# A change to a kernel

A Trainium2 kernel in Tile for eight cores. Each change is traced through the code before it is run; then its result is given, and at the end why.

## The reference

~~~python
import numpy as np
import jax
import jax.numpy as jnp
def _softmax(x, axis=-1):
    return jax.nn.softmax(x, axis=axis)
def _gelu(x):
    return jax.nn.gelu(x, approximate=True)
def _silu(x):
    return jax.nn.silu(x)
def _sigmoid(x):
    return jax.nn.sigmoid(x)
def _layernorm(x, axis=-1, eps=1e-5):
    m = jnp.mean(x, axis=axis, keepdims=True)
    v = jnp.var(x, axis=axis, keepdims=True)
    return (x - m) / jnp.sqrt(v + eps)
def _scatter_add(tgt, idx, src, axis=0):
    return tgt.at[idx].add(src)
def _segment_sum(src, seg, n):
    return jax.ops.segment_sum(src, seg, n)
kernel_name = 'mk_conv_preact_d1_conv_nchw256_d2cb5a'
def setup_float32(seed: int = 0):
    np.random.seed(seed)
    _w = jnp.asarray
    def _rec_inputs():
        import jax
        import jax.numpy as jnp
        _gk = jax.random.key(0)
        x = -0.0003957 + 1 * jax.random.normal(jax.random.fold_in(_gk, 1), (16, 256, 56, 56), jnp.float32)
        return x
    x = _rec_inputs()
    def _L0_conv_setup():
        import jax, jax.numpy as jnp
        import numpy as np
        DIM, K, B, H, W = (256, 7, 16, 56, 56)
        EPS = 1e-05
        def _conv(x, w, pad, groups=1):
            return jax.lax.conv_general_dilated(x, w, window_strides=(1, 1), padding=[(pad, pad), (pad, pad)], dimension_numbers=('NCHW', 'OIHW', 'NCHW'), feature_group_count=groups)
        def _bn(x, g, b, m, v):
            scale = g / jnp.sqrt(v + EPS)
            bias = b - m * scale
            return x * scale[None, :, None, None] + bias[None, :, None, None]
        def _silu(x):
            return x * jax.nn.sigmoid(x)
        key = jax.random.key(0)
        ks = jax.random.split(key, 12)
        f = lambda k_, shp, s=0.05: jax.random.normal(k_, shp, jnp.float32) * s
        d = {'x': jax.random.normal(ks[0], (B, DIM, H, W), jnp.float32), 'w3': f(ks[1], (DIM, DIM, 3, 3)), 'g1': 1.0 + f(ks[2], (DIM,)), 'b1': f(ks[3], (DIM,)), 'm1': f(ks[4], (DIM,)), 'v1': jax.random.uniform(ks[4], (DIM,), jnp.float32) + 0.5, 'w1': f(ks[5], (DIM, DIM, 1, 1)), 'g2': 1.0 + f(ks[6], (DIM,)), 'b2': f(ks[7], (DIM,)), 'm2': f(ks[8], (DIM,)), 'v2': jax.random.uniform(ks[8], (DIM,), jnp.float32) + 0.5, 'dw7': f(ks[9], (DIM, 1, 7, 7)), 'dwk': f(ks[10], (DIM, 1, K, K)), 'g3': 1.0 + f(ks[11], (DIM,)), 'b3': f(ks[11], (DIM,)), 'm3': f(ks[11], (DIM,)), 'v3': jax.random.uniform(ks[11], (DIM,), jnp.float32) + 0.5}
        return d
    _L0_conv_all = _L0_conv_setup()
    _L0_conv_in = {k: v for k, v in _L0_conv_all.items() if k in ('w3', 'g1', 'b1', 'm1', 'v1', 'w1', 'g2', 'b2', 'm2', 'v2', 'dw7', 'dwk', 'g3', 'b3', 'm3', 'v3', )}
    del _L0_conv_all
    return {
        "x": x,
        "L0_conv_w3": _L0_conv_in["w3"],
        "L0_conv_g1": _L0_conv_in["g1"],
        "L0_conv_b1": _L0_conv_in["b1"],
        "L0_conv_m1": _L0_conv_in["m1"],
        "L0_conv_v1": _L0_conv_in["v1"],
        "L0_conv_w1": _L0_conv_in["w1"],
        "L0_conv_g2": _L0_conv_in["g2"],
        "L0_conv_b2": _L0_conv_in["b2"],
        "L0_conv_m2": _L0_conv_in["m2"],
        "L0_conv_v2": _L0_conv_in["v2"],
        "L0_conv_dw7": _L0_conv_in["dw7"],
        "L0_conv_dwk": _L0_conv_in["dwk"],
        "L0_conv_g3": _L0_conv_in["g3"],
        "L0_conv_b3": _L0_conv_in["b3"],
        "L0_conv_m3": _L0_conv_in["m3"],
        "L0_conv_v3": _L0_conv_in["v3"],
    }
def reference_float32(x, L0_conv_w3, L0_conv_g1, L0_conv_b1, L0_conv_m1, L0_conv_v1, L0_conv_w1, L0_conv_g2, L0_conv_b2, L0_conv_m2, L0_conv_v2, L0_conv_dw7, L0_conv_dwk, L0_conv_g3, L0_conv_b3, L0_conv_m3, L0_conv_v3):
    import jax
    import jax.numpy as jnp
    def _L0_conv_ref(x, w3, g1, b1, m1, v1, w1, g2, b2, m2, v2, dw7, dwk, g3, b3, m3, v3):
        import jax, jax.numpy as jnp
        import numpy as np
        DIM, K, B, H, W = (256, 7, 16, 56, 56)
        EPS = 1e-05
        def _conv(x, w, pad, groups=1):
            return jax.lax.conv_general_dilated(x, w, window_strides=(1, 1), padding=[(pad, pad), (pad, pad)], dimension_numbers=('NCHW', 'OIHW', 'NCHW'), feature_group_count=groups)
        def _bn(x, g, b, m, v):
            scale = g / jnp.sqrt(v + EPS)
            bias = b - m * scale
            return x * scale[None, :, None, None] + bias[None, :, None, None]
        def _silu(x):
            return x * jax.nn.sigmoid(x)
        rep = _silu(_bn(_conv(x, w3, 1), g1, b1, m1, v1) + _bn(_conv(x, w1, 0), g2, b2, m2, v2))
        y = rep + _conv(x, dw7, 3, groups=DIM) + _conv(x, dwk, K // 2, groups=DIM)
        return _silu(_bn(y, g3, b3, m3, v3))
    def _gn(v, G=32, eps=1e-5):
        B_, C_, H_, W_ = v.shape
        g = v.reshape(B_, G, C_ // G, H_, W_)
        m = jnp.mean(g, axis=(2, 3, 4), keepdims=True)
        s = jnp.var(g, axis=(2, 3, 4), keepdims=True)
        return ((g - m) / jnp.sqrt(s + eps)).reshape(v.shape)
    def _ln_c(v, eps=1e-6):
        m = jnp.mean(v, axis=1, keepdims=True)
        s = jnp.var(v, axis=1, keepdims=True)
        return (v - m) / jnp.sqrt(s + eps)
    def _ln_t(v, eps=1e-5):
        m = jnp.mean(v, axis=-1, keepdims=True)
        s = jnp.var(v, axis=-1, keepdims=True)
        return (v - m) / jnp.sqrt(s + eps)
    def _to_tokens(v):
        B_, C_, H_, W_ = v.shape
        return v.reshape(B_, C_, H_ * W_).transpose(0, 2, 1)
    def _from_tokens(t, like):
        B_, C_, H_, W_ = like.shape
        return t.transpose(0, 2, 1).reshape(B_, C_, H_, W_)
    x = x + _L0_conv_ref(_gn(x), L0_conv_w3, L0_conv_g1, L0_conv_b1, L0_conv_m1, L0_conv_v1, L0_conv_w1, L0_conv_g2, L0_conv_b2, L0_conv_m2, L0_conv_v2, L0_conv_dw7, L0_conv_dwk, L0_conv_g3, L0_conv_b3, L0_conv_m3, L0_conv_v3)
    return x
_drawn_inputs = setup_float32
def setup_float32(seed=0):
    import zlib
    import numpy as np
    out = dict(_drawn_inputs(seed))
    spreads = {}
    factors = {'L0_conv_b1': 3.752,
     'L0_conv_m1': 3.216,
     'L0_conv_g2': 3.666,
     'L0_conv_b2': 3.26,
     'L0_conv_m2': 3.269,
     'L0_conv_b3': 3.17,
     'L0_conv_m3': 3.018}
    for name, (base, spread) in spreads.items():
        noise = np.random.default_rng([zlib.crc32(name.encode()), seed]).standard_normal(out[name].shape)
        drawn = base * np.exp(spread * noise) if base else spread * noise
        out[name] = jnp.asarray(drawn.astype(out[name].dtype))
    for name, factor in factors.items():
        out[name] = (out[name] * factor).astype(out[name].dtype)
    return out
def setup_inputs():
    return {k: jnp.asarray(v).astype(jnp.bfloat16) for k, v in setup_float32(0).items()}
def reference(**inputs):
    out = reference_float32(**{k: v.astype(jnp.float32) for k, v in inputs.items()})
    return jax.tree.map(lambda v: v.astype(jnp.bfloat16), out)
~~~

## The kernel

This version passes the check below.

~~~python
import concourse.tile as tile
from concourse import mybir, bass
from concourse.libnrt import PhysicalAddress
from concourse.masks import make_identity
from concourse.replica_groups import get_dma_mask_from_physical, logical_to_physical_core_id
BF = mybir.dt.bfloat16
F32 = mybir.dt.float32
ET = mybir.EngineType
AF = mybir.ActivationFunctionType
ALU = mybir.AluOpType
HW = 3136
W = 56
RPC = 8
CH = RPC * W
NCH = 7
PW = 62
PR = 63
BR = 60
PAR = ["g1", "b1", "m1", "v1", "g2", "b2", "m2", "v2", "g3", "b3", "m3", "v3"]
def input_shard_spec():
    return {"x": (("core_a", "core_b", "hbm"), None, None, None)}
def arm_route(arm):
    rank = arm.logical % 8
    lead = (arm.logical - rank) % 128
    pd = logical_to_physical_core_id(lead, arm.node_id_4, trn_type="TRN2")
    return rank, PhysicalAddress.from_phys(pd), get_dma_mask_from_physical(arm.pa.phys, pd)
def kernel(tc, ins, outs):
    nc = tc.nc
    out = outs[0]
    x = ins["x"]
    p_ = {k[len("L0_conv_"):]: v for k, v in ins.items() if k.startswith("L0_conv_")}
    outv = out.rearrange("n c h w -> n c (h w)")
    xv = x.rearrange("n (b p) h w -> p n b (h w)", p=128)
    units = [(i, b) for i in range(2) for b in range(2)]
    NP = len(units) * NCH
    gat = [nc.dram_tensor(f"gat{k}", [8, 128, CH], BF, kind="Internal") for k in range(NP)]
    with tc.sbuf_pool(name="const", bufs=1) as cp, \
            tc.sbuf_pool(name="big", bufs=1) as bp, \
            tc.sbuf_pool(name="rep", bufs=2) as rp, \
            tc.sbuf_pool(name="bsets", bufs=2) as bs, \
            tc.sbuf_pool(name="work", bufs=4) as wp, \
            tc.psum_pool(name="psd", bufs=3) as psd, \
            tc.psum_pool(name="psw", bufs=3) as psw, \
            tc.psum_pool(name="pst", bufs=2) as pst:
        xt = {}
        for i, b in units:
            xt[i, b] = bp.tile([128, HW], BF, name=f"xt{i}{b}")
        w3r, w1r = [], []
        for i, b in units[:2]:
            nc.sync.dma_start(out=xt[i, b][:], in_=xv[:, i, b, :])
        for m in range(2):
            t = bp.tile([128, 2304], BF, name=f"w3r{m}")
            nc.scalar.dma_start(out=t[:], in_=p_["w3"][m * 128:(m + 1) * 128].rearrange("o i kh kw -> o (i kh kw)"))
            w3r.append(t)
            t = bp.tile([128, 256], BF, name=f"w1r{m}")
            nc.scalar.dma_start(out=t[:], in_=p_["w1"][m * 128:(m + 1) * 128].rearrange("o i kh kw -> o (i kh kw)"))
            w1r.append(t)
        par = cp.tile([128, 12, 2], BF, name="par")
        for n, k in enumerate(PAR):
            nc.gpsimd.dma_start(out=par[:, n, :], in_=p_[k].rearrange("(b p) -> p b", p=128))
        ka = cp.tile([128, 8, 56], BF, name="ka")
        kb_ = cp.tile([128, 8, 56], BF, name="kb")
        nc.vector.memset(ka[:], 0.0)
        nc.vector.memset(kb_[:], 0.0)
        for r in range(4):
            for t, k in ((ka, "dw7"), (kb_, "dwk")):
                src = p_[k].rearrange("(s c) o kh kw -> c s (o kh kw)", c=32)
                nc.sync.dma_start(out=t[32 * r:32 * r + 32, :, 0:49 - 7 * r], in_=src[:, :, 7 * r:49])
        for i, b in units[2:]:
            nc.sync.dma_start(out=xt[i, b][:], in_=xv[:, i, b, :])
        ident = cp.tile([128, 128], BF, name="ident")
        make_identity(nc, ident[:])
        G = cp.tile([128, 128], F32, name="G")
        nc.gpsimd.memset(G[:], 0.125)
        g3d = G[:].rearrange("p (a c) -> p a c", c=8)
        nc.gpsimd.affine_select(out=g3d, in_=g3d, compare_op=ALU.is_ge, fill=0.0, base=0,
                                pattern=[[-8, 16], [0, 8]], channel_multiplier=1)
        nc.gpsimd.affine_select(out=g3d, in_=g3d, compare_op=ALU.is_ge, fill=0.0, base=7,
                                pattern=[[8, 16], [0, 8]], channel_multiplier=-1)
        mh = cp.tile([128, 8], F32, name="mh")
        nc.gpsimd.memset(mh[:], -0.5)
        mask32 = cp.tile([128, 32], BF, name="mask32")
        nc.vector.tensor_add(out=mask32[:], in0=ident[:, 0:32], in1=ident[:, 32:64])
        nc.vector.tensor_add(out=mask32[:], in0=mask32[:], in1=ident[:, 64:96])
        nc.vector.tensor_add(out=mask32[:], in0=mask32[:], in1=ident[:, 96:128])
        pf = cp.tile([128, 12, 2], F32, name="pf")
        nc.vector.tensor_copy(out=pf[:], in_=par[:])
        p4 = pf[:].rearrange("p (n q) b -> p n q b", q=4)
        ve = cp.tile([128, 3, 2], F32, name="ve")
        nc.vector.tensor_scalar(out=ve[:], in0=p4[:, :, 3, :], scalar1=1e-5, scalar2=None, op0=ALU.add)
        rs = cp.tile([128, 3, 2], F32, name="rs")
        nc.gpsimd.tensor_tensor(out=rs[:], in0=ve[:], in1=mh[:, 0:6].rearrange("p (a b) -> p a b", b=2), op=ALU.pow)
        sc = cp.tile([128, 3, 2], F32, name="sc")
        nc.vector.tensor_mul(out=sc[:], in0=rs[:], in1=p4[:, :, 0, :])
        bi = cp.tile([128, 3, 2], F32, name="bi")
        nc.vector.tensor_mul(out=bi[:], in0=sc[:], in1=p4[:, :, 2, :])
        nc.vector.tensor_sub(out=bi[:], in0=p4[:, :, 1, :], in1=bi[:])
        b12 = cp.tile([128, 2], F32, name="b12")
        nc.vector.tensor_add(out=b12[:], in0=bi[:, 0, :], in1=bi[:, 1, :])
        xn = {}
        for i, b in units:
            xn[i, b] = bp.tile([128, PR, PW], BF, name=f"xn{i}{b}")
            t = xn[i, b]
            nc.gpsimd.memset(t[:, 0:3, :], 0.0)
            nc.gpsimd.memset(t[:, 59:PR, :], 0.0)
            nc.gpsimd.memset(t[:, 3:59, 0:3], 0.0)
            nc.gpsimd.memset(t[:, 3:59, 59:62], 0.0)
        def norm(i, b):
            st = wp.tile([128, 7, 6], F32, name="st")
            for c in range(7):
                nc.vector.bn_stats(out=st[:, c, :], in_=xt[i, b][:, c * CH:(c + 1) * CH])
            mv = wp.tile([128, 2], F32, name="mv")
            nc.vector.bn_aggr(out=mv[:], in_=st[:])
            ex = wp.tile([128, 2], F32, name="ex")
            nc.vector.tensor_copy(out=ex[:, 0:1], in_=mv[:, 0:1])
            nc.vector.scalar_tensor_tensor(out=ex[:, 1:2], in0=mv[:, 0:1], scalar=mv[:, 0:1], in1=mv[:, 1:2],
                                           op0=ALU.mult, op1=ALU.add)
            ps = pst.tile([128, 512], F32, name="tp")
            nc.tensor.matmul(ps[:, 0:2], lhsT=G[:], rhs=ex[:], start=True, stop=True)
            gm = wp.tile([128, 2], F32, name="gm")
            nc.vector.tensor_copy(out=gm[:], in_=ps[:, 0:2])
            vg = wp.tile([128, 1], F32, name="vg")
            nc.vector.tensor_mul(out=vg[:], in0=gm[:, 0:1], in1=gm[:, 0:1])
            nc.vector.tensor_scalar(out=vg[:], in0=vg[:], scalar1=gm[:, 1:2], scalar2=-1.0, op0=ALU.subtract, op1=ALU.mult)
            nc.vector.tensor_scalar(out=vg[:], in0=vg[:], scalar1=0.0, scalar2=1e-5, op0=ALU.max, op1=ALU.add)
            rstd = wp.tile([128, 1], F32, name="rstd")
            nc.gpsimd.tensor_tensor(out=rstd[:], in0=vg[:], in1=mh[:, 0:1], op=ALU.pow)
            nc.vector.tensor_scalar(out=xn[i, b][:, 3:59, 3:59],
                                    in0=xt[i, b][:].rearrange("p (h w) -> p h w", w=W),
                                    scalar1=gm[:, 0:1], scalar2=rstd[:], op0=ALU.subtract, op1=ALU.mult)
        wT = cp.tile([128, 2, 2, 9, 128], BF, name="wT")
        def dense_weights(m):
            ws = bp.tile([128, 2304], BF, name=f"ws{m}")
            nc.vector.tensor_scalar(out=ws[:], in0=w3r[m][:], scalar1=sc[:, 0, m:m + 1], scalar2=None, op0=ALU.mult)
            t1 = wp.tile([128, 256], F32, name="t1")
            nc.vector.tensor_scalar(out=t1[:], in0=w1r[m][:], scalar1=sc[:, 1, m:m + 1], scalar2=None, op0=ALU.mult)
            v3 = w3r[m][:].rearrange("p (i t) -> p i t", t=9)
            s3 = ws[:].rearrange("p (i t) -> p i t", t=9)
            nc.vector.scalar_tensor_tensor(out=s3[:, :, 4], in0=v3[:, :, 4], scalar=sc[:, 0, m:m + 1], in1=t1[:],
                                           op0=ALU.mult, op1=ALU.add)
            for kb in range(2):
                for t0 in range(0, 9, 5):
                    n = min(5, 9 - t0)
                    ps = pst.tile([128, 1024], BF, name="tp")
                    for t in range(n):
                        nc.tensor.transpose(ps[:, t * 128:(t + 1) * 128], s3[:, kb * 128:(kb + 1) * 128, t0 + t], ident[:])
                    nc.scalar.copy(out=wT[:, kb, m, t0:t0 + n, :].rearrange("p t o -> p (t o)"), in_=ps[:, 0:n * 128])
        kw = cp.tile([128, 8, 56], BF, name="kw")
        wD = cp.tile([128, 16, 7, 32], BF, name="wD")
        def dw_weights():
            nc.gpsimd.tensor_add(out=kw[:], in0=ka[:], in1=kb_[:])
            src = kw[:].rearrange("p s (g t) -> p (s g) t", g=2)[:, :, 0:7]
            nc.vector.tensor_mul(out=wD[:], in0=src.unsqueeze(3).to_broadcast([128, 16, 7, 32]),
                                 in1=mask32[:].unsqueeze(1).unsqueeze(1).to_broadcast([128, 16, 7, 32]))
        norm(0, 0)
        dense_weights(0)
        norm(0, 1)
        dense_weights(1)
        dw_weights()
        norm(1, 0)
        norm(1, 1)
        sets = {}
        def make_sets(i, b):
            t = bs.tile([128, 4, BR, PW], BF, name="bset")
            for r in range(4):
                for j in range(4):
                    n = min(BR, PR - r)
                    nc.sync.dma_start(out=t[32 * r:32 * r + 32, j, 0:n, :], in_=xn[i, b][32 * j:32 * j + 32, r:r + n, :])
            sets[i, b] = t
        groups = [list(range(8))]
        with tc.collective(replica_groups=groups, shared_outs=[g[:] for g in gat], sems=NP) as cc:
            for u, (i, b) in enumerate(units):
                make_sets(i, b)
                rep = rp.tile([128, HW], BF, name="rep")
                for c in range(NCH):
                    ps = psd.tile([128, CH], F32, name="psd")
                    n = 0
                    for kb in range(2):
                        for kh in range(3):
                            for kw_ in range(3):
                                nc.tensor.matmul(ps[:], lhsT=wT[:, kb, b, kh * 3 + kw_, :],
                                                 rhs=xn[i, kb][:, c * RPC + 2 + kh:c * RPC + 2 + kh + RPC, 2 + kw_:2 + kw_ + W],
                                                 start=n == 0, stop=n == 17)
                                n += 1
                    nc.scalar.activation(out=rep[:, c * CH:(c + 1) * CH], in_=ps[:], func=AF.Silu, bias=b12[:, b:b + 1], scale=1.0)
                bt = sets[i, b]
                for c in range(NCH):
                    ps = psw.tile([128, CH], F32, name="psw")
                    for p in range(14):
                        g, d = divmod(p, 7)
                        for j in range(4):
                            nc.tensor.matmul(ps[32 * j:32 * j + 32, :], lhsT=wD[:, (b * 4 + j) * 2 + g, d, :],
                                             rhs=bt[:, j, c * RPC + 4 * g:c * RPC + 4 * g + RPC, d:d + W],
                                             start=p == 0, stop=p == 13, tile_position=(0, 32 * j))
                    cs = slice(c * CH, (c + 1) * CH)
                    t = wp.tile([128, CH], F32, name="t")
                    nc.vector.tensor_add(out=t[:], in0=ps[:], in1=rep[:, cs])
                    y = wp.tile([128, CH], BF, name="y")
                    nc.scalar.activation(out=y[:], in_=t[:], func=AF.Silu, bias=bi[:, 2, b:b + 1], scale=sc[:, 2, b:b + 1])
                    nc.vector.tensor_add(out=xt[i, b][:, cs], in0=xt[i, b][:, cs], in1=y[:])
                for arm in tc.SwitchCoreId([ET.Pool], n=256):
                    rank, tpa, mask = arm_route(arm)
                    if rank == 0 and u == 0:
                        cc.wait_entry_barrier(synchronizes=[g[:] for g in gat])
                    for c in range(NCH):
                        k = u * NCH + c
                        if rank == 0:
                            cc.wait_inc(cc.sems[k], 3 * 16 + 4 * 8, acquire=[gat[k][:]])
                        else:
                            cc.remote_dma(gat[k][rank], xt[i, b][:, c * CH:(c + 1) * CH], remote_sem=cc.sems[k],
                                          pid=tpa.pnc, routing_id=tpa.rid, dma_engine_mask=mask)
                for arm in tc.SwitchCoreId([ET.SP], n=256):
                    if arm.logical % 8 == 0:
                        for c in range(NCH):
                            cs = slice(c * CH, (c + 1) * CH)
                            bsl = slice(b * 128, (b + 1) * 128)
                            nc.sync.dma_start(out=outv[i, bsl, cs], in_=xt[i, b][:, cs])
                            nc.sync.dma_start(out=outv[2 + i:16:2, bsl, cs], in_=gat[u * NCH + c][1:8])
~~~

## The check

Each version is built for the chip and then run in the instruction-level simulator with its race detector on. The run must end, and the outputs must be finite and agree with the reference within bounds. A version can fail by a data race, a semaphore race, a deadlock, NaN or inf, wrong values, a read of memory that it has not written, or a refusal by the build. The simulator fills memory that was never written with NaN and refuses most reads of bytes that still belong to an earlier tile. Tile gives a tile its slot at its first write; tiles of one tag take their slots in the order in which the code first writes them, while other ready work may be reordered; a deadlock over slots is found when the kernel is built.

## Change 1, to the kernel above

~~~diff
--- before.py
+++ after.py
@@ -5,18 +5,18 @@
 from concourse.replica_groups import get_dma_mask_from_physical, logical_to_physical_core_id
 BF = mybir.dt.bfloat16
 F32 = mybir.dt.float32
+HF = mybir.dt.float16
 ET = mybir.EngineType
 AF = mybir.ActivationFunctionType
 ALU = mybir.AluOpType
 HW = 3136
 W = 56
-RPC = 8
-CH = RPC * W
-NCH = 7
 PW = 62
-PR = 63
-BR = 60
+NB = 7
+BW = NB * W
+CHUNKS = [(0, 2), (2, 2), (4, 2), (6, 1)]
 PAR = ["g1", "b1", "m1", "v1", "g2", "b2", "m2", "v2", "g3", "b3", "m3", "v3"]
+GI = [[3, -2, -2, 1, 1, 0], [0, -2, 2, 2, -2, 0], [0, -2, -2, 4, 4, 12]]
 def input_shard_spec():
     return {"x": (("core_a", "core_b", "hbm"), None, None, None)}
 def arm_route(arm):
@@ -32,44 +32,45 @@
     outv = out.rearrange("n c h w -> n c (h w)")
     xv = x.rearrange("n (b p) h w -> p n b (h w)", p=128)
     units = [(i, b) for i in range(2) for b in range(2)]
-    NP = len(units) * NCH
-    gat = [nc.dram_tensor(f"gat{k}", [8, 128, CH], BF, kind="Internal") for k in range(NP)]
+    NC = len(CHUNKS)
+    NP = len(units) * NC
+    gat = [nc.dram_tensor(f"gat{k}", [8, 128, CHUNKS[k % NC][1] * 8 * W], BF, kind="Internal") for k in range(NP)]
+    Z = nc.dram_tensor("ztab", [256, 147], BF, kind="Internal")
     with tc.sbuf_pool(name="const", bufs=1) as cp, \
-            tc.sbuf_pool(name="big", bufs=1) as bp, \
-            tc.sbuf_pool(name="rep", bufs=2) as rp, \
-            tc.sbuf_pool(name="bsets", bufs=2) as bs, \
-            tc.sbuf_pool(name="work", bufs=4) as wp, \
-            tc.psum_pool(name="psd", bufs=3) as psd, \
-            tc.psum_pool(name="psw", bufs=3) as psw, \
-            tc.psum_pool(name="pst", bufs=2) as pst:
-        xt = {}
-        for i, b in units:
-            xt[i, b] = bp.tile([128, HW], BF, name=f"xt{i}{b}")
-        w3r, w1r = [], []
-        for i, b in units[:2]:
-            nc.sync.dma_start(out=xt[i, b][:], in_=xv[:, i, b, :])
+            tc.sbuf_pool(name="stacks", bufs=2) as sp, \
+            tc.sbuf_pool(name="small", bufs=4) as wp, \
+            tc.sbuf_pool(name="evp", bufs=3) as ep, \
+            tc.psum_pool(name="psd", bufs=2) as psd, \
+            tc.psum_pool(name="psw", bufs=2) as psw:
+        xt = {u: cp.tile([128, HW], BF, name=f"xt{u[0]}{u[1]}") for u in units}
+        xn = cp.tile([128, 14, NB, PW], BF, name="xn")
+        V = [cp.tile([128, 6, 58, 14], HF, name=f"V{b}") for b in range(2)]
+        wU = cp.tile([128, 2, 2, 3, 6, 128], HF, name="wU")
+        wD = cp.tile([112, 32, 8, 56], BF, name="wD")
+        dpl = [cp.tile([128, 6, 28, 14], HF, name=f"dpl{h}") for h in range(2)]
+        d4 = cp.tile([128, 3, 392], HF, name="d4")
+        tt = cp.tile([128, 6, 392], HF, name="tt")
+        par = cp.tile([128, 12, 2], BF, name="par")
+        kn = cp.tile([128, 2, 2, 49], BF, name="kn")
+        kz = cp.tile([128, 2, 147], BF, name="kz")
+        setup = tc.sbuf_pool(name="setup", bufs=1)
+        su = setup.__enter__()
+        w3r = [su.tile([128, 2304], BF, name=f"w3r{m}") for m in range(2)]
+        w1r = [su.tile([128, 256], BF, name=f"w1r{m}") for m in range(2)]
+        ws = [su.tile([128, 2304], HF, name=f"ws{m}") for m in range(2)]
+        ident = su.tile([128, 128], BF, name="ident")
+        idn = su.tile([128, 3, 6, 128], HF, name="idn")
+        half = HW // 2
+        nc.sync.dma_start(out=xt[0, 0][:, 0:half], in_=xv[:, 0, 0, 0:half])
+        nc.scalar.dma_start(out=xt[0, 0][:, half:HW], in_=xv[:, 0, 0, half:HW])
+        for n, k in enumerate(("dw7", "dwk")):
+            nc.scalar.dma_start(out=kn[:, n], in_=p_[k].rearrange("(b p) o kh kw -> p b (o kh kw)", p=128))
+        for n, k in enumerate(PAR):
+            (nc.sync if n % 2 else nc.scalar).dma_start(out=par[:, n, :], in_=p_[k].rearrange("(b p) -> p b", p=128))
+        nc.sync.dma_start(out=xt[0, 1][:], in_=xv[:, 0, 1, :])
         for m in range(2):
-            t = bp.tile([128, 2304], BF, name=f"w3r{m}")
-            nc.scalar.dma_start(out=t[:], in_=p_["w3"][m * 128:(m + 1) * 128].rearrange("o i kh kw -> o (i kh kw)"))
-            w3r.append(t)
-            t = bp.tile([128, 256], BF, name=f"w1r{m}")
-            nc.scalar.dma_start(out=t[:], in_=p_["w1"][m * 128:(m + 1) * 128].rearrange("o i kh kw -> o (i kh kw)"))
-            w1r.append(t)
-        par = cp.tile([128, 12, 2], BF, name="par")
-        for n, k in enumerate(PAR):
-            nc.gpsimd.dma_start(out=par[:, n, :], in_=p_[k].rearrange("(b p) -> p b", p=128))
-        ka = cp.tile([128, 8, 56], BF, name="ka")
-        kb_ = cp.tile([128, 8, 56], BF, name="kb")
-        nc.vector.memset(ka[:], 0.0)
-        nc.vector.memset(kb_[:], 0.0)
-        for r in range(4):
-            for t, k in ((ka, "dw7"), (kb_, "dwk")):
-                src = p_[k].rearrange("(s c) o kh kw -> c s (o kh kw)", c=32)
-                nc.sync.dma_start(out=t[32 * r:32 * r + 32, :, 0:49 - 7 * r], in_=src[:, :, 7 * r:49])
-        for i, b in units[2:]:
-            nc.sync.dma_start(out=xt[i, b][:], in_=xv[:, i, b, :])
-        ident = cp.tile([128, 128], BF, name="ident")
-        make_identity(nc, ident[:])
+            nc.scalar.dma_start(out=w3r[m][:], in_=p_["w3"][m * 128:(m + 1) * 128].rearrange("o i kh kw -> o (i kh kw)"))
+            nc.scalar.dma_start(out=w1r[m][:], in_=p_["w1"][m * 128:(m + 1) * 128].rearrange("o i kh kw -> o (i kh kw)"))
         G = cp.tile([128, 128], F32, name="G")
         nc.gpsimd.memset(G[:], 0.125)
         g3d = G[:].rearrange("p (a c) -> p a c", c=8)
@@ -79,44 +80,34 @@
                                 pattern=[[8, 16], [0, 8]], channel_multiplier=-1)
         mh = cp.tile([128, 8], F32, name="mh")
         nc.gpsimd.memset(mh[:], -0.5)
-        mask32 = cp.tile([128, 32], BF, name="mask32")
-        nc.vector.tensor_add(out=mask32[:], in0=ident[:, 0:32], in1=ident[:, 32:64])
-        nc.vector.tensor_add(out=mask32[:], in0=mask32[:], in1=ident[:, 64:96])
-        nc.vector.tensor_add(out=mask32[:], in0=mask32[:], in1=ident[:, 96:128])
-        pf = cp.tile([128, 12, 2], F32, name="pf")
-        nc.vector.tensor_copy(out=pf[:], in_=par[:])
-        p4 = pf[:].rearrange("p (n q) b -> p n q b", q=4)
-        ve = cp.tile([128, 3, 2], F32, name="ve")
-        nc.vector.tensor_scalar(out=ve[:], in0=p4[:, :, 3, :], scalar1=1e-5, scalar2=None, op0=ALU.add)
-        rs = cp.tile([128, 3, 2], F32, name="rs")
-        nc.gpsimd.tensor_tensor(out=rs[:], in0=ve[:], in1=mh[:, 0:6].rearrange("p (a b) -> p a b", b=2), op=ALU.pow)
-        sc = cp.tile([128, 3, 2], F32, name="sc")
-        nc.vector.tensor_mul(out=sc[:], in0=rs[:], in1=p4[:, :, 0, :])
-        bi = cp.tile([128, 3, 2], F32, name="bi")
-        nc.vector.tensor_mul(out=bi[:], in0=sc[:], in1=p4[:, :, 2, :])
-        nc.vector.tensor_sub(out=bi[:], in0=p4[:, :, 1, :], in1=bi[:])
-        b12 = cp.tile([128, 2], F32, name="b12")
-        nc.vector.tensor_add(out=b12[:], in0=bi[:, 0, :], in1=bi[:, 1, :])
-        xn = {}
-        for i, b in units:
-            xn[i, b] = bp.tile([128, PR, PW], BF, name=f"xn{i}{b}")
-            t = xn[i, b]
-            nc.gpsimd.memset(t[:, 0:3, :], 0.0)
-            nc.gpsimd.memset(t[:, 59:PR, :], 0.0)
-            nc.gpsimd.memset(t[:, 3:59, 0:3], 0.0)
-            nc.gpsimd.memset(t[:, 3:59, 59:62], 0.0)
-        def norm(i, b):
+        nc.vector.memset(kz[:], 0.0)
+        nc.vector.memset(wD[:, 0:16].bitcast(F32), 0.0)
+        nc.gpsimd.memset(xn[:, :, :, 0:3], 0.0)
+        nc.gpsimd.memset(xn[:, :, :, 59:62], 0.0)
+        nc.gpsimd.memset(xn[:, 0:3, 0, :], 0.0)
+        nc.gpsimd.memset(xn[:, 11:14, 6, :], 0.0)
+        make_identity(nc, ident[:])
+        for kw_ in range(3):
+            for v in range(6):
+                nc.gpsimd.tensor_scalar(out=idn[:, kw_, v, :], in0=ident[:], scalar1=float(GI[kw_][v]), scalar2=0.0,
+                                        op0=ALU.mult, op1=ALU.add)
+        nc.gpsimd.memset(wD[:, 16:32].bitcast(F32), 0.0)
+        for b in range(2):
+            nc.gpsimd.memset(V[b][:, :, 0:1, :], 0.0)
+            nc.gpsimd.memset(V[b][:, :, 57:58, :], 0.0)
+        for h in range(2):
+            nc.gpsimd.memset(dpl[h][:, 0, :, 0:1], 0.0)
+            nc.gpsimd.memset(dpl[h][:, 5, :, 13:14], 0.0)
+        def stats(i, b):
             st = wp.tile([128, 7, 6], F32, name="st")
             for c in range(7):
-                nc.vector.bn_stats(out=st[:, c, :], in_=xt[i, b][:, c * CH:(c + 1) * CH])
+                nc.vector.bn_stats(out=st[:, c, :], in_=xt[i, b][:, c * 448:(c + 1) * 448])
             mv = wp.tile([128, 2], F32, name="mv")
             nc.vector.bn_aggr(out=mv[:], in_=st[:])
-            ex = wp.tile([128, 2], F32, name="ex")
-            nc.vector.tensor_copy(out=ex[:, 0:1], in_=mv[:, 0:1])
-            nc.vector.scalar_tensor_tensor(out=ex[:, 1:2], in0=mv[:, 0:1], scalar=mv[:, 0:1], in1=mv[:, 1:2],
+            nc.vector.scalar_tensor_tensor(out=mv[:, 1:2], in0=mv[:, 0:1], scalar=mv[:, 0:1], in1=mv[:, 1:2],
                                            op0=ALU.mult, op1=ALU.add)
-            ps = pst.tile([128, 512], F32, name="tp")
-            nc.tensor.matmul(ps[:, 0:2], lhsT=G[:], rhs=ex[:], start=True, stop=True)
+            ps = psw.tile([128, BW], F32, name="psw")
+            nc.tensor.matmul(ps[:, 0:2], lhsT=G[:], rhs=mv[:], start=True, stop=True)
             gm = wp.tile([128, 2], F32, name="gm")
             nc.vector.tensor_copy(out=gm[:], in_=ps[:, 0:2])
             vg = wp.tile([128, 1], F32, name="vg")
@@ -125,94 +116,204 @@
             nc.vector.tensor_scalar(out=vg[:], in0=vg[:], scalar1=0.0, scalar2=1e-5, op0=ALU.max, op1=ALU.add)
             rstd = wp.tile([128, 1], F32, name="rstd")
             nc.gpsimd.tensor_tensor(out=rstd[:], in0=vg[:], in1=mh[:, 0:1], op=ALU.pow)
-            nc.vector.tensor_scalar(out=xn[i, b][:, 3:59, 3:59],
-                                    in0=xt[i, b][:].rearrange("p (h w) -> p h w", w=W),
-                                    scalar1=gm[:, 0:1], scalar2=rstd[:], op0=ALU.subtract, op1=ALU.mult)
-        wT = cp.tile([128, 2, 2, 9, 128], BF, name="wT")
+            nb = wp.tile([128, 1], F32, name="nb")
+            nc.vector.tensor_scalar(out=nb[:], in0=gm[:, 0:1], scalar1=rstd[:], scalar2=-1.0, op0=ALU.mult, op1=ALU.mult)
+            return rstd[:], nb[:]
+        def stack(i, b, rstd, nb):
+            x3 = xt[i, b][:].rearrange("p (k r w) -> p r k w", k=NB, r=8)
+            for o_, i_ in ((xn[:, 3:11, :, 3:59], x3),
+                           (xn[:, 0:3, 1:7, 3:59], x3[:, 5:8, 0:6, :]),
+                           (xn[:, 11:14, 0:6, 3:59], x3[:, 0:3, 1:7, :])):
+                nc.vector.tensor_scalar(out=o_, in0=i_, scalar1=rstd, scalar2=nb, op0=ALU.mult, op1=ALU.add)
+            t = sp.tile([112, 16, NB, PW], BF, name="stk")
+            for g in range(16):
+                nc.sync.dma_start(out=t[:, g].rearrange("p k w -> p (k w)"),
+                                  in_=xn[8 * g:8 * g + 8].rearrange("p r k w -> p (r k w)"))
+            return t
+        def dw_table():
+            nc.vector.tensor_add(out=kz[:, :, 49:98], in0=kn[:, 0], in1=kn[:, 1])
+            nc.sync.dma_start(out=Z[:, :].rearrange("(b p) f -> p b f", p=128), in_=kz[:])
+        def dw_weights(b):
+            z = Z[:, :]
+            for c in range(8):
+                src = bass.AP(z.tensor, (b * 128 + c) * 147, [[7, 14], [8 * 147, 16], [1, 56]])
+                nc.sync.dma_start(out=wD[14 * c:14 * c + 14, 16 * b:16 * b + 16, c, :], in_=src)
+        pf = cp.tile([128, 12, 2], F32, name="pf")
+        ve = cp.tile([128, 3, 2], F32, name="ve")
+        rs = cp.tile([128, 3, 2], F32, name="rs")
+        sc = cp.tile([128, 3, 2], F32, name="sc")
+        bi = cp.tile([128, 3, 2], F32, name="bi")
+        b12 = cp.tile([128, 2], F32, name="b12")
+        def bn_params():
+            nc.vector.tensor_copy(out=pf[:], in_=par[:])
+            p4 = pf[:].rearrange("p (n q) b -> p n q b", q=4)
+            nc.vector.tensor_scalar(out=ve[:], in0=p4[:, :, 3, :], scalar1=1e-5, scalar2=None, op0=ALU.add)
+            nc.gpsimd.tensor_tensor(out=rs[:], in0=ve[:], in1=mh[:, 0:6].rearrange("p (a b) -> p a b", b=2), op=ALU.pow)
+            nc.vector.tensor_mul(out=sc[:], in0=rs[:], in1=p4[:, :, 0, :])
+            nc.vector.tensor_mul(out=bi[:], in0=sc[:], in1=p4[:, :, 2, :])
+            nc.vector.tensor_sub(out=bi[:], in0=p4[:, :, 1, :], in1=bi[:])
+            nc.vector.tensor_add(out=b12[:], in0=bi[:, 0, :], in1=bi[:, 1, :])
         def dense_weights(m):
-            ws = bp.tile([128, 2304], BF, name=f"ws{m}")
-            nc.vector.tensor_scalar(out=ws[:], in0=w3r[m][:], scalar1=sc[:, 0, m:m + 1], scalar2=None, op0=ALU.mult)
+            nc.vector.tensor_scalar(out=ws[m][:], in0=w3r[m][:], scalar1=sc[:, 0, m:m + 1], scalar2=None, op0=ALU.mult)
             t1 = wp.tile([128, 256], F32, name="t1")
             nc.vector.tensor_scalar(out=t1[:], in0=w1r[m][:], scalar1=sc[:, 1, m:m + 1], scalar2=None, op0=ALU.mult)
             v3 = w3r[m][:].rearrange("p (i t) -> p i t", t=9)
-            s3 = ws[:].rearrange("p (i t) -> p i t", t=9)
+            s3 = ws[m][:].rearrange("p (i t) -> p i t", t=9)
             nc.vector.scalar_tensor_tensor(out=s3[:, :, 4], in0=v3[:, :, 4], scalar=sc[:, 0, m:m + 1], in1=t1[:],
                                            op0=ALU.mult, op1=ALU.add)
             for kb in range(2):
-                for t0 in range(0, 9, 5):
-                    n = min(5, 9 - t0)
-                    ps = pst.tile([128, 1024], BF, name="tp")
-                    for t in range(n):
-                        nc.tensor.transpose(ps[:, t * 128:(t + 1) * 128], s3[:, kb * 128:(kb + 1) * 128, t0 + t], ident[:])
-                    nc.scalar.copy(out=wT[:, kb, m, t0:t0 + n, :].rearrange("p t o -> p (t o)"), in_=ps[:, 0:n * 128])
-        kw = cp.tile([128, 8, 56], BF, name="kw")
-        wD = cp.tile([128, 16, 7, 32], BF, name="wD")
-        def dw_weights():
-            nc.gpsimd.tensor_add(out=kw[:], in0=ka[:], in1=kb_[:])
-            src = kw[:].rearrange("p s (g t) -> p (s g) t", g=2)[:, :, 0:7]
-            nc.vector.tensor_mul(out=wD[:], in0=src.unsqueeze(3).to_broadcast([128, 16, 7, 32]),
-                                 in1=mask32[:].unsqueeze(1).unsqueeze(1).to_broadcast([128, 16, 7, 32]))
-        norm(0, 0)
+                for kh in range(3):
+                    ps = psd.tile([128, 3, 512], F32, name="psd")
+                    for kw_ in range(3):
+                        lt = s3[:, kb * 128:(kb + 1) * 128, kh * 3 + kw_]
+                        for h in range(2):
+                            lo = 1 if (h == 0 and kw_ > 0) else 0
+                            hi = 2 if (h == 1 and kw_ == 1) else 3
+                            nc.tensor.matmul(ps[:, h, lo * 128:hi * 128], lhsT=lt, rhs=idn[:, kw_, h * 3 + lo:h * 3 + hi, :],
+                                             start=kw_ == 0, stop=kw_ == 2)
+                    o_ = wU[:, m, kb, kh, :, :].rearrange("p (h v) o -> p h (v o)", h=2)
+                    nc.scalar.mul(out=o_, in_=ps[:, 0:2, 0:384], mul=1.0 / 12.0)
+        def planes(i, b, h, rstd, nb):
+            d = dpl[h]
+            x4 = xt[i, b][:, h * half:(h + 1) * half].rearrange("p (h t q) -> p h t q", h=28, q=4)
+            for k in range(4):
+                nc.scalar.activation(out=d[:, k + 1], in_=x4[:, :, :, k], func=AF.Identity, bias=nb, scale=rstd)
+            nc.scalar.activation(out=d[:, 0, :, 1:14], in_=x4[:, :, 0:13, 3], func=AF.Identity, bias=nb, scale=rstd)
+            nc.scalar.activation(out=d[:, 5, :, 0:13], in_=x4[:, :, 1:14, 0], func=AF.Identity, bias=nb, scale=rstd)
+            nc.vector.tensor_scalar(out=d4[:], in0=d[:, 0:3].rearrange("p k h t -> p k (h t)"), scalar1=4.0, scalar2=None, op0=ALU.mult)
+            D = [d[:, k].rearrange("p h t -> p (h t)") for k in range(6)]
+            o = [V[b][:, v, 1 + 28 * h:29 + 28 * h, :].rearrange("p h t -> p (h t)") for v in range(6)]
+            c, e2, f, g, a_, b_ = [tt[:, k] for k in range(6)]
+            sub, add = nc.vector.tensor_sub, nc.vector.tensor_add
+            sub(out=a_, in0=D[4], in1=d4[:, 2])
+            sub(out=b_, in0=D[3], in1=d4[:, 1])
+            add(out=o[1], in0=a_, in1=b_)
+            sub(out=o[2], in0=a_, in1=b_)
+            sub(out=c, in0=D[4], in1=D[2])
+            sub(out=f, in0=d4[:, 0], in1=d4[:, 2])
+            add(out=o[0], in0=f, in1=c)
+            sub(out=e2, in0=D[3], in1=D[1])
+            sub(out=g, in0=D[5], in1=D[3])
+            nc.vector.tensor_scalar(out=e2, in0=e2, scalar1=2.0, scalar2=None, op0=ALU.mult)
+            add(out=o[3], in0=c, in1=e2)
+            sub(out=o[4], in0=c, in1=e2)
+            sub(out=g, in0=g, in1=e2)
+            sub(out=o[5], in0=g, in1=e2)
+        def dw_step(b, stk, Dn, j):
+            ps = psw.tile([128, BW], F32, name="psw")
+            for d in range(7):
+                for h in range(2):
+                    g = 2 * j + h
+                    lt = wD[:, 16 * b + g].rearrange("p c (o k) -> p k (c o)", k=7)[:, d]
+                    nc.tensor.matmul(ps[64 * h:64 * h + 64, :], lhsT=lt, rhs=stk[:, g, :, d:d + W],
+                                     start=d == 0, stop=d == 6, tile_position=(0, 64 * h))
+            ev = ep.tile([128, BW], BF, name="ev")
+            nc.scalar.copy(out=ev[:], in_=ps[:])
+            nc.scalar.dma_start(out=Dn[16 * j:16 * j + 16].rearrange("p o f -> p (o f)"), in_=ev[:])
+        nrm = {}
+        nrm[0, 0] = stats(0, 0)
+        stk = {}
+        dw_table()
+        stk[0, 0] = stack(0, 0, *nrm[0, 0])
+        dw_weights(0)
+        bn_params()
         dense_weights(0)
-        norm(0, 1)
+        nrm[0, 1] = stats(0, 1)
+        stk[0, 1] = stack(0, 1, *nrm[0, 1])
+        dw_weights(1)
         dense_weights(1)
-        dw_weights()
-        norm(1, 0)
-        norm(1, 1)
-        sets = {}
-        def make_sets(i, b):
-            t = bs.tile([128, 4, BR, PW], BF, name="bset")
-            for r in range(4):
-                for j in range(4):
-                    n = min(BR, PR - r)
-                    nc.sync.dma_start(out=t[32 * r:32 * r + 32, j, 0:n, :], in_=xn[i, b][32 * j:32 * j + 32, r:r + n, :])
-            sets[i, b] = t
+        for b in range(2):
+            nc.sync.dma_start(out=xt[1, b][:], in_=xv[:, 1, b, :])
+        setup.__exit__(None, None, None)
         groups = [list(range(8))]
-        with tc.collective(replica_groups=groups, shared_outs=[g[:] for g in gat], sems=NP) as cc:
-            for u, (i, b) in enumerate(units):
-                make_sets(i, b)
-                rep = rp.tile([128, HW], BF, name="rep")
-                for c in range(NCH):
-                    ps = psd.tile([128, CH], F32, name="psd")
-                    n = 0
-                    for kb in range(2):
-                        for kh in range(3):
-                            for kw_ in range(3):
-                                nc.tensor.matmul(ps[:], lhsT=wT[:, kb, b, kh * 3 + kw_, :],
-                                                 rhs=xn[i, kb][:, c * RPC + 2 + kh:c * RPC + 2 + kh + RPC, 2 + kw_:2 + kw_ + W],
-                                                 start=n == 0, stop=n == 17)
-                                n += 1
-                    nc.scalar.activation(out=rep[:, c * CH:(c + 1) * CH], in_=ps[:], func=AF.Silu, bias=b12[:, b:b + 1], scale=1.0)
-                bt = sets[i, b]
-                for c in range(NCH):
-                    ps = psw.tile([128, CH], F32, name="psw")
-                    for p in range(14):
-                        g, d = divmod(p, 7)
-                        for j in range(4):
-                            nc.tensor.matmul(ps[32 * j:32 * j + 32, :], lhsT=wD[:, (b * 4 + j) * 2 + g, d, :],
-                                             rhs=bt[:, j, c * RPC + 4 * g:c * RPC + 4 * g + RPC, d:d + W],
-                                             start=p == 0, stop=p == 13, tile_position=(0, 32 * j))
-                    cs = slice(c * CH, (c + 1) * CH)
-                    t = wp.tile([128, CH], F32, name="t")
-                    nc.vector.tensor_add(out=t[:], in0=ps[:], in1=rep[:, cs])
-                    y = wp.tile([128, CH], BF, name="y")
-                    nc.scalar.activation(out=y[:], in_=t[:], func=AF.Silu, bias=bi[:, 2, b:b + 1], scale=sc[:, 2, b:b + 1])
-                    nc.vector.tensor_add(out=xt[i, b][:, cs], in0=xt[i, b][:, cs], in1=y[:])
+        with tc.sbuf_pool(name="late", bufs=2, reuse_waits="tile") as lp, \
+                tc.collective(replica_groups=groups, shared_outs=[g[:] for g in gat], sems=NP) as cc:
+            state = {"entered": False}
+            def dw_all(i, b, extra):
+                Dn = lp.tile([128, 8, BW], BF, name="Dn")
+                for j in range(8):
+                    dw_step(b, stk[i, b], Dn, j)
+                    if extra and j % 2 == 1:
+                        extra.pop(0)()
+                return Dn
+            def exchange(u, c0, c1):
+                i, b = units[u]
                 for arm in tc.SwitchCoreId([ET.Pool], n=256):
                     rank, tpa, mask = arm_route(arm)
-                    if rank == 0 and u == 0:
+                    if rank == 0 and not state["entered"]:
                         cc.wait_entry_barrier(synchronizes=[g[:] for g in gat])
-                    for c in range(NCH):
-                        k = u * NCH + c
+                    for c in range(c0, c1):
+                        k = u * NC + c
+                        b0, nb_ = CHUNKS[c]
+                        cs = slice(b0 * 8 * W, (b0 + nb_) * 8 * W)
                         if rank == 0:
                             cc.wait_inc(cc.sems[k], 3 * 16 + 4 * 8, acquire=[gat[k][:]])
                         else:
-                            cc.remote_dma(gat[k][rank], xt[i, b][:, c * CH:(c + 1) * CH], remote_sem=cc.sems[k],
+                            cc.remote_dma(gat[k][rank], xt[i, b][:, cs], remote_sem=cc.sems[k],
                                           pid=tpa.pnc, routing_id=tpa.rid, dma_engine_mask=mask)
+                state["entered"] = True
                 for arm in tc.SwitchCoreId([ET.SP], n=256):
                     if arm.logical % 8 == 0:
-                        for c in range(NCH):
-                            cs = slice(c * CH, (c + 1) * CH)
+                        for c in range(c0, c1):
+                            b0, nb_ = CHUNKS[c]
+                            cs = slice(b0 * 8 * W, (b0 + nb_) * 8 * W)
                             bsl = slice(b * 128, (b + 1) * 128)
                             nc.sync.dma_start(out=outv[i, bsl, cs], in_=xt[i, b][:, cs])
-                            nc.sync.dma_start(out=outv[2 + i:16:2, bsl, cs], in_=gat[u * NCH + c][1:8])
+                            nc.sync.dma_start(out=outv[2 + i:16:2, bsl, cs], in_=gat[u * NC + c][1:8])
+            def dense(u, Dn, extra):
+                i, b = units[u]
+                for c, (b0, nb_) in enumerate(CHUNKS):
+                    R = nb_ * 8
+                    N = R * 14
+                    ps = psd.tile([128, 3, 512], F32, name="psd")
+                    for v in range(6):
+                        for n in range(6):
+                            kb, kh = divmod(n, 3)
+                            nc.tensor.matmul(ps[:, v // 2, (v % 2) * N:(v % 2) * N + N], lhsT=wU[:, b, kb, kh, v, :],
+                                             rhs=V[kb][:, v, b0 * 8 + kh:b0 * 8 + kh + R, :],
+                                             start=n == 0, stop=n == 5)
+                    mt = lp.tile([128, 6, 224], HF, name="m")
+                    m = mt[:].rearrange("p v f -> p (v f)")[:, 0:6 * N].rearrange("p (v f) -> p v f", v=6)
+                    nc.scalar.copy(out=m.rearrange("p (h v) f -> p h (v f)", v=2), in_=ps[:, :, 0:2 * N])
+                    sd = lp.tile([128, 4, 224], HF, name="sd")[:, :, 0:N]
+                    m13, m24 = m[:, 1:5:2, :], m[:, 2:5:2, :]
+                    nc.vector.tensor_add(out=sd[:, 0:2], in0=m13, in1=m24)
+                    nc.vector.tensor_sub(out=sd[:, 2:4], in0=m13, in1=m24)
+                    hs = lp.tile([128, 3, 224], HF, name="hs")[:, :, 0:N]
+                    nc.vector.tensor_scalar(out=hs[:, 0], in0=sd[:, 1], scalar1=0.5, scalar2=None, op0=ALU.mult)
+                    nc.vector.tensor_scalar(out=hs[:, 1], in0=sd[:, 3], scalar1=4.0, scalar2=None, op0=ALU.mult)
+                    nc.vector.tensor_scalar(out=hs[:, 2], in0=sd[:, 1], scalar1=2.0, scalar2=None, op0=ALU.mult)
+                    y4 = lp.tile([128, 4, 224], HF, name="y4")[:, :, 0:N]
+                    t2 = lp.tile([128, 2, 224], HF, name="t2")[:, :, 0:N]
+                    nc.vector.tensor_add(out=t2, in0=m[:, 0:6:5, :], in1=sd[:, 0:3:2, :])
+                    nc.vector.tensor_add(out=y4[:, 0:4:3, :], in0=t2, in1=hs[:, 0:2])
+                    nc.vector.tensor_add(out=y4[:, 1], in0=sd[:, 2], in1=sd[:, 3])
+                    nc.vector.tensor_add(out=y4[:, 2], in0=sd[:, 0], in1=hs[:, 2])
+                    rep = lp.tile([128, 896], BF, name="rep")[:, 0:R * W]
+                    nc.scalar.activation(out=rep.rearrange("p (f q) -> p q f", q=4), in_=y4, func=AF.Silu,
+                                         bias=b12[:, b:b + 1], scale=1.0)
+                    if extra:
+                        extra.pop(0)()
+                    t = lp.tile([128, 896], BF, name="t")[:, 0:R * W]
+                    dv = Dn[:].rearrange("p o (k w) -> p o k w", w=W)[:, ::-1, b0:b0 + nb_, :].rearrange("p o k w -> p k o w")
+                    nc.vector.tensor_add(out=t.rearrange("p (k o w) -> p k o w", k=nb_, o=8),
+                                         in0=rep.rearrange("p (k o w) -> p k o w", k=nb_, o=8), in1=dv)
+                    y = lp.tile([128, 896], BF, name="y")[:, 0:R * W]
+                    nc.scalar.activation(out=y, in_=t, func=AF.Silu, bias=bi[:, 2, b:b + 1], scale=sc[:, 2, b:b + 1])
+                    cs = slice(b0 * 8 * W, (b0 + nb_) * 8 * W)
+                    nc.vector.tensor_add(out=xt[i, b][:, cs], in0=xt[i, b][:, cs], in1=y)
+                    if c == 1:
+                        exchange(u, 0, 2)
+                exchange(u, 2, NC)
+            Dn = {}
+            Dn[0] = dw_all(0, 0, [lambda h=h: planes(0, 0, h, *nrm[0, 0]) for h in range(2)])
+            Dn[1] = dw_all(0, 1, [lambda h=h: planes(0, 1, h, *nrm[0, 1]) for h in range(2)])
+            def prep(b):
+                nrm[1, b] = stats(1, b)
+                stk[1, b] = stack(1, b, *nrm[1, b])
+            dense(0, Dn[0], [lambda: prep(0)])
+            dense(1, Dn[1], [lambda: prep(1)])
+            Dn[2] = dw_all(1, 0, [lambda h=h: planes(1, 0, h, *nrm[1, 0]) for h in range(2)])
+            Dn[3] = dw_all(1, 1, [lambda h=h: planes(1, 1, h, *nrm[1, 1]) for h in range(2)])
+            dense(2, Dn[2], [])
+            dense(3, Dn[3], [])
~~~

### Trace

1. Hunks in order.
 - Constants: `CHUNKS` replaces seven 8-row chunks; `GI` and `HF` are new.
 - DRAM: 16 `gat` tensors, plus a table `Z` [256,147].
 - Pools: `stacks` 2, `small` 4, `evp` 3, `setup` 1, `late` 2; PSUM `psd` 2 and `psw` 2.
 - Loads and memsets: parameters move to SP/ACT; `kz`, `wD`, `xn`, `V`, `dpl` get zeros; `idn` is built.
 - `norm` becomes `stats` plus `stack`; depthwise weights go through `Z`.
 - Dense weights become a six-point transform `wU`; `planes` fills `V`.
 - `dw_step`, `dense` and `exchange` replace the unit loop.

2. Space. Each `psd` tile is 3*512*4 = 6144 B, three banks; two are six. Each `psw` tile is 1568 B, one bank; two more make eight, all that exist. SBUF per partition: `const` holds 25088 (xt) + 12152 (xn) + 19488 (V) + 18432 (wU) + 28672 (wD) + 9408 (dpl) + 2352 + 4704 + about 2000 = about 122300. `stacks` adds 27776, `small` about 5500, `evp` about 2400: about 158000. `setup` adds about 24300. `late` is 2*20160 = 40320, opened after `setup.__exit__`, so the peak is about 198300. The Trainium skill puts about 208 KiB (212992 B) in reach on trn2. It fits.

3. Is the filter transform right? Rows of `GI` read down v: v0 = (3,0,0), v1 = (-2,-2,-2), v2 = (-2,2,-2), v3 = (1,2,4), v4 = (1,-2,4), v5 = (0,0,12), all over 12. This is F(4,3) with v3 and v4 doubled. The output side must halve those: y0 = m0+s1+0.5*s3, y1 = d1+d3, y2 = s1+2*s3, y3 = d1+4*d3+m5. `hs` holds 0.5*s3, 4*d3, 2*s3; `m[:, 0:6:5]` picks 0 and 5, `sd[:, 0:3:2]` picks s1 and d1, `y4[:, 0:4:3]` picks 0 and 3. All four match.

4. Input side. o0 = 4D0-4D2+D4-D2; o1, o2 = (D4-4D2) ± (D3-4D1); o3, o4 = (D4-D2) ± 2(D3-D1); o5 = D5-D3-4(D3-D1). These are the F(4,3) rows. Planes: `d[:, k + 1]` is x[4t+k], `d[:, 0, :, 1:14]` is x[4t-1], plane 5 is x[4t+4]; the ends at t=0 and t=13 are the memset zeros. `V` rows 0 and 57 are zero; row 1+28h onward holds x. Last chunk: 48+2+8 = 58, the end of V. No unwritten element.

5. `dense_weights` PSUM. At kw_=0 both halves write columns 0:384 with start; kw_=1 writes v1..v2 and v3..v4; kw_=2 writes v1..v2 and v3..v5. The skipped coefficients are zero (v0 at kw 1 and 2, v5 at kw 1). Does the start in half 1 clear half 0? Half 1 is another bank, since 512 fp32 fill one. Do v0's columns, which see no matmul with stop, matter? The Trainium skill's PSUM page says last_mm has no observable effect on hardware. Both operands are fp16; `lhsT` is [o,i], so the result is [i,o], as `wU[:, b, kb, kh, v, :]` needs.

6. `dense` PSUM: N = 16*14 = 224, two groups at 0:224 and 224:448 of one bank. Group v=0 runs n=0..5 before v=1 starts, so the second clear touches bits of a finished group only. For the last chunk N=112, `m` uses 672 columns and the slices of `sd`, `hs`, `y4` and `t2` stay in 0:112. The copy reads 3 banks only after their matmuls.

7. Depthwise rows. `xn[:, 3:11]` is rows 8k..8k+7, 0:3 is rows 5..7 of band k-1, 11:14 is rows 0..2 of band k+1; band 0's top and band 6's bottom are memset, as are columns 0:3 and 59:62. The stack DMA takes 8 partitions by 14 rows of 434 to 112 partitions: 8*14 = 112, same element order. The SBUF source takes partitions in dim 0 alone and stays inside its row.

8. Depthwise weights. `src` gives index 7r + (7o'+d), at most 91+55 = 146 < 147. The kernel starts at 49, so kh = r+o'-7; with o' = 7-o this is r-o. Outside 0..6 the index falls in kz's zeros (kh=7 gives 98). Channel b*128+c+8g matches `xn[8 * g:8 * g + 8]`. Other c columns of those partitions are the wD zeros; 16 groups per half cover both memsets. The o reversal is undone by `[:, ::-1, ...]` in `dv`.

9. `dw_step`: output partitions 64h+8c+o', group 2j+h, so channel 16j+8h+c; the DMA flattens 128 rows into 16 partitions by 8 by 392, agreeing. The two h chains interleave with start at d=0 each, in disjoint quadrants, which the PSUM page calls independent. K=112, 392 columns.

10. Is `Z` ordered between its write and the eight reads per block? Both are SP DMAs, and queue order would not be enough: the DMA page requires a wait on the first DMA's completion. The edge must come from dependency tracking. `Z` is a plain DRAM tensor, like `gat`, whose SP read depends on Pool's `acquire=[gat[k][:]]`, an ordering only tracking of such tensors supplies. The hand-built AP names the same `z.tensor`. This likely closes, with some dependence on the builder.

11. Slots. `stk` has four allocations over two slots; the third is written in `dense(0)` after `dw_all(0, 0)` consumed the first. `Dn` third is written after `dense(0)`. `rstd` and `nb` are four tiles over four slots, all held legally. `xn` is rewritten only after its stack DMAs read it, a tracked dependency. `extra` pops at j=1 and j=3, then is empty. No slot cycle.

12. Order of data: `planes(1, b)` overwrites V after `dense(1)` in program order, and reads xt[1,b] before `dense(2)` or `dense(3)` updates it. The xt columns sent in `exchange(u, 0, 2)` are 0:1792; chunks 2 and 3 update 1792 upward. No later writer touches sent bytes.

13. Semaphores. k = 4u+c runs 0..15, each waited once for 80, with seven senders each sending once; 128 source partitions as before. `entered` is set after the arm loop, so every rank 0 arm of the first exchange has the entry wait. Pool on rank 0 now blocks before `prep(1)`'s pow. Do the senders need rank 0 to advance past that? Their sends read their own xt and need nothing that rank 0 does past that; rank 0 resumes when they arrive. No cycle.

14. Legality: Pool touches SBUF only; PSUM is written by TensorE alone; DVE inputs start at partition 0. Operands have at most three free dimensions. `reuse_waits="tile"`, the negative slice and `bitcast` rest on the builder. The fp16 transform with fp32 PSUM and bf16 depthwise output stays of the order of the bf16 rounding already present.

15. No fault followed to a failure. The riskiest new access is the read of `Z` by the hand-built AP, closed by tracking of the named tensor; next come builder forms in step 14. The forecast is a pass.

Verdict before the run: it passes the check (chance of passing: 77 in 100).

### Result

The version passed the check.

## Why change 1 passed

A near version gave wrong values:

~~~text
AssertionError: relative error 1.737993e+00 > 2e-2
assert 1.7379925561406144 < 0.02
~~~

From that version to this one:

~~~diff
--- before.py
+++ after.py
@@ -17,5 +17,5 @@
 CHUNKS = [(0, 2), (2, 2), (4, 2), (6, 1)]
 PAR = ["g1", "b1", "m1", "v1", "g2", "b2", "m2", "v2", "g3", "b3", "m3", "v3"]
-GI = [[3, -2, -2, 2, 2, 0], [0, -2, 2, 4, -4, 0], [0, -2, -2, 8, 8, 12]]
+GI = [[3, -2, -2, 1, 1, 0], [0, -2, 2, 2, -2, 0], [0, -2, -2, 4, 4, 12]]
 def input_shard_spec():
     return {"x": (("core_a", "core_b", "hbm"), None, None, None)}
~~~

The near version breaks the split of one convolution transform between filter and output code. `GI[kw_][v]`, scaled by `mul=1.0 / 12.0`, gives v3 = (1,2,4)/12 and v4 = (1,-2,4)/12. The standard six-point transform for four outputs has half of that, (0.5,±1,2)/12, with output weights of size 1, 2, 4, 8 for these two products. `dense` applies 0.5 (`hs[:, 0]`), 1 (`sd[:, 2]` plus `sd[:, 3]`), 2 (`hs[:, 2]`) and 4 (`hs[:, 1]`). Each is half of the standard weight, so the doubled filter cancels exactly.

The near version's line has v3 = (2,4,8)/12 and v4 = (2,-4,8)/12, four times the standard filter, with the same output weights. The products m3 and m4 enter every output column twice too large. All values stay finite, so the check reports `relative error 1.737993e+00 > 2e-2`. Only the `GI` line differs between the two runs.

The deciding rule is the algebra of the code itself: filter scale times output weight must equal the standard product at each point.

The trace in hindsight. Step 3 decided it: it recounted the columns of `GI`, found v3 and v4 doubled, and matched them to 0.5, 1, 2 and 4; step 4 closed the input side. The last step ranked the read of `Z` above this pairing, where the near version failed.

Step 13 is false in "Pool on rank 0 now blocks before `prep(1)`'s pow" and "rank 0 resumes when they arrive": `cc.wait_inc` by default executes nothing and holds no engine; later accesses to `gat[k]` wait for the count of 80.

Steps 10 and 14 rested partly on unseen builder behaviour. The pass settles, for the checker, the order on `Z`, the builder forms `reuse_waits="tile"`, the negative slice and `bitcast`, and the fp16 accuracy; it says nothing of the chip.

To carry over. When a direct convolution is replaced by a transform with rescaled filter points, multiply each point's filter factor by its weight in every output and compare the products with the standard transform.
